# A change to a kernel

A Trainium2 kernel in raw Bass for eight cores. Each change is traced through the code before it is run; then its result is given, and at the end why.

## The inputs

From the reference program:

~~~python
kernel_name = 'mk_hybrid_d1_jaxref_1024_7cc195'
~~~

The reference program's inputs, by name, type and shape, before any split over the cores:

~~~text
L0_attn_a_x: float32 [8, 2048, 1024]
L0_attn_a_Wq: float32 [1024, 1024]
L0_attn_a_bq: float32 [1024]
L0_attn_a_Wk: float32 [1024, 1024]
L0_attn_a_bk: float32 [1024]
L0_attn_a_Wv: float32 [1024, 1024]
L0_attn_a_bv: float32 [1024]
L0_attn_b_Wq: float32 [1024, 1024]
L0_attn_b_Wk: float32 [1024, 1024]
L0_attn_b_Wv: float32 [1024, 1024]
L0_attn_b_gq: float32 [64]
L0_attn_b_gk: float32 [64]
L0_attn_b_Wo: float32 [1024, 1024]
L0_attn_b_bo: float32 [1024]
L0_attn_b_ln_w: float32 [1024]
L0_attn_b_ln_b: float32 [1024]
L0_ffn_Wg: float32 [1024, 8]
L0_ffn_A: float32 [8, 1024, 16]
L0_ffn_B: float32 [8, 16, 1024]
~~~

## The kernel

This version passes the check below. Parts that the changes do not touch are left out, as marked.

~~~python
from collections import namedtuple
import numpy as np
import concourse.bass as bass
import concourse.mybir as mybir
from concourse.bass_utils import run_bass_kernel_spmd
from concourse.ap import AP
F32 = mybir.dt.float32
BF16 = mybir.dt.bfloat16
AF = mybir.ActivationFunctionType
ALU = mybir.AluOpType
AX = mybir.AxisListType
D = 1024
DC = 8
H = 16
HP = 8
HD = 64
NE = 8
NR = 16
T = 2048
TC = 16
THRESH = 0.29514
SHARP = 15.0
EPS = 1e-5
AWN = NE * NR + NE
XS = 5
def Sems(nc, stage, names):
    return namedtuple(stage, names)(*[nc.alloc_semaphore(f"{stage}_{n}")
                                      for n in names.split()])
def build_core():
    nc = bass.Bass("TRN2", target_bir_lowering=False)
    dram = {"x": nc.dram_tensor("x", [T, D], F32, kind="ExternalInput")}
    for nm, shp in [("aWq", [D, D]), ("aWk", [D, D]), ("aWv", [D, D]),
# ... lines 33 to 37 left out
        dram[nm] = nc.dram_tensor(nm, shp, F32, kind="ExternalInput")
    dy = nc.dram_tensor("y", [T, D], F32, kind="ExternalOutput")
    dskew = nc.dram_tensor("skew", [128 * 2177], BF16, kind="Internal")
    ds3 = nc.dram_tensor("s3", [3 * D], BF16, kind="Internal")
    drn = nc.dram_tensor("rn", [24 * 4096], F32, kind="Internal")
    dxb1 = nc.dram_tensor("xb1", [T, D], F32, kind="Internal")
    def xrows(dt_, tc):
        return dt_.ap()[128 * tc:128 * (tc + 1), :]
    ones_row = nc.alloc_sbuf_tensor([1, 512], BF16)
    ones_col = nc.alloc_sbuf_tensor([128, 1], BF16)
    ident = nc.alloc_sbuf_tensor([128, 128], BF16)
    E2rep = nc.alloc_sbuf_tensor([128, 128], BF16)
    identf = nc.alloc_sbuf_tensor([128, 128], F32)
    lnwc = nc.alloc_sbuf_tensor([128, DC], F32)
    lnbc = nc.alloc_sbuf_tensor([128, DC], F32)
    lnbh = nc.alloc_sbuf_tensor([128, DC], BF16)
    qkb = nc.alloc_sbuf_tensor([128, 2 * DC], F32)
    mhalf = nc.alloc_sbuf_tensor([128, 1], F32)
    mvB = nc.alloc_sbuf_tensor([128, 2 * TC], F32)
    mvC = nc.alloc_sbuf_tensor([128, 2 * TC], F32)
    mvD = nc.alloc_sbuf_tensor([128, 2 * TC], F32)
    veps = nc.alloc_sbuf_tensor([128, TC], F32)
    rsB = nc.alloc_sbuf_tensor([128, TC], F32)
    nmB = nc.alloc_sbuf_tensor([128, TC], F32)
    rsD = nc.alloc_sbuf_tensor([128, TC], F32)
    nmD = nc.alloc_sbuf_tensor([128, TC], F32)
    w2C = nc.alloc_sbuf_tensor([128, 2 * TC], F32)
    r2C = nc.alloc_sbuf_tensor([128, 2 * TC], F32)
    nmC = nc.alloc_sbuf_tensor([128, TC], F32)
    swC = nc.alloc_sbuf_tensor([128, TC], F32)
    cfac = nc.alloc_sbuf_tensor([128, TC], F32)
    m8 = nc.alloc_sbuf_tensor([128, 2 * 8], F32)
    nsum = nc.alloc_sbuf_tensor([128, 2], F32)
    sg8 = nc.alloc_sbuf_tensor([128, 2 * 8], F32)
    cw8 = nc.alloc_sbuf_tensor([128, 2 * 8], F32)
    AW = nc.alloc_sbuf_tensor([128, DC * AWN], BF16)
    B_all = nc.alloc_sbuf_tensor([128, D], BF16)
    gq2rep = nc.alloc_sbuf_tensor([128, 128], BF16)
    E2C = nc.alloc_sbuf_tensor([128, 2], F32)
    E2b = nc.alloc_sbuf_tensor([128, 2], BF16)
    rr = nc.alloc_sbuf_tensor([128, 2 * 32], F32)
    graw = nc.alloc_sbuf_tensor([128, 32], F32)
    gat = nc.alloc_sbuf_tensor([128, 32], F32)
    rT = nc.alloc_sbuf_tensor([32, 2 * 128], F32)
    gk2 = nc.alloc_sbuf_tensor([128, 2], BF16)
    gcol = nc.alloc_sbuf_tensor([128, 2], F32)
    usumb = nc.alloc_sbuf_tensor([128, DC], BF16)
    bqcol = nc.alloc_sbuf_tensor([128, DC], BF16)
    ntok = nc.alloc_sbuf_tensor([1, 1], BF16)
    st6 = nc.alloc_sbuf_tensor([128, 2 * 12], F32)
    scf1 = nc.alloc_sbuf_tensor([128, 1024], F32)
    scb1 = nc.alloc_sbuf_tensor([128, 1024], BF16)
    xt = nc.alloc_sbuf_tensor([128, XS * 1024], F32)
    brow = nc.alloc_sbuf_tensor([1, D], BF16)
    Wb0 = nc.alloc_sbuf_tensor([128, DC * 1024], BF16)
    fmA = nc.alloc_sbuf_tensor([128, DC * T], BF16)
    act2 = nc.alloc_sbuf_tensor([128, TC * 1024], BF16)
    Wb1 = nc.alloc_sbuf_tensor([128, DC * 1024], BF16)
    act1 = nc.alloc_sbuf_tensor([128, TC * 1024], BF16)
    act3 = nc.alloc_sbuf_tensor([128, TC * 1024], BF16)
    colT = act2
    RB = AP(xt.ap().tensor, 0, [[XS * 1024, 128], [1, 2048]]).bitcast(BF16)
# ... lines 100 to 105 left out
    def salloc(shape, dt_):
        g_ = nc.sbuf_tensor(shape, dt_)
        open_.append(g_)
        handle = g_.__enter__()
        return handle
    def sfree_all():
        while open_:
            open_.pop().__exit__(None, None, None)
# ... lines 114 to 125 left out
    gqs = scf1[:, 0:512]
# ... lines 127 to 131 left out
    pA = nc.alloc_psum_tensor([128, 1024], F32)
    pB = nc.alloc_psum_tensor([128, 1024], F32)
    pP1 = nc.alloc_psum_tensor([128, 1024], F32)
    pP2 = nc.alloc_psum_tensor([128, 1024], F32)
# ... lines 136 to 142 left out
    def psab(i):
        return pA if i % 2 == 0 else pB
    SROW = ((pA, 0), (pB, 0), (pP1, 0), (pP2, 0), (pA, 0), (pA, 512), (pB, 0), (pB, 512))
    def s_psum(r):
        ps, o = SROW[r]
        return ps[:, o:o + 1024 - 128 * r]
    def s_row(r):
        return act2[:, 1024 * r + 128 * r:1024 * (r + 1)]
    def s_left(r):
        return AP(act2.ap().tensor, 1024 * (r + 1) + 128 * r,
                  [[TC * 1024, 128], [1024, 7 - r], [1, 128]])
    def l_psum(r):
        o = 1024 * (r % 2)
        return pEb[:, o:o + 128 * (7 - r)]
    def prow(j):
        return act2[:, 8192 + 1024 * j:8192 + 1024 * (j + 1)]
    def wq_psum(g):
        o = 1024 * (g % 2)
        return (pAb if g % 4 < 2 else pBb)[:, o:o + 1024]
    def rotated(ic, nn):
        a = (512 * nn - 128 * ic) % 1024
        w = min(512, 1024 - a)
        return ((0, a, w),) if w == 512 else ((0, a, w), (w, 0, 512 - w))
    def block_at(b):
        if b < 16:
            hp, q = b // 2, b % 2
        else:
            hp, q = b % HP, 2 + (b - 16) // HP
        return hp, T * hp + 512 * q
    JOBS = [jb for hp in range(HP) for jb in (("K", hp), ("A", hp))]
    JOBS += [("B", hp) for hp in range(HP)]
    NJ = len(JOBS)
    CHUNKS = [(j, c) for j in range(NJ) for c in range(4 if JOBS[j][0] == "K" else 2)]
    NCH = len(CHUNKS)
    END = [sum(4 if kind == "K" else 2 for kind, _ in JOBS[:j + 1]) for j in range(NJ)]
    PRE = END[JOBS.index(("K", 2))]
    JPRE = 4
    def job_tiles(j):
        return 16 if JOBS[j][0] == "K" else 8
    def job_ended(n):
        return [j for j in range(JPRE, NJ) if END[j] == n]
    def chunk_dst(n):
        j, c = CHUNKS[n]
        kind, hp = JOBS[j]
        o = T * hp + 512 * c + (1024 if kind == "B" else 0)
        return (act3 if kind == "K" else act2)[:, o:o + 512]
    def chunk_bias(n):
        kind, hp = JOBS[CHUNKS[n][0]]
        return qkb[:, hp:hp + 1] if kind == "K" else qkb[:, DC + hp:DC + hp + 1]
    def chunk_sq(n):
        return sqb[:, 512 * (n % 8):512 * (n % 8) + 512]
    def chunk_ps(n):
        if n >= PRE:
            return pP2[:, 0:512]
        return psab(n // 2)[:, 512 * (n % 2):512 * (n % 2) + 512]
    def chunk_rb(n):
        j, c = CHUNKS[n]
        o = 512 * c + (0 if JOBS[j][0] == "K" else 2048)
        return Rb[:, o:o + 512]
    SUMMED = [JPRE + sum(5 * (END[j] - PRE) + 4 < i for j in range(JPRE, NJ))
              for i in range(TC * 32)]
    TURNED = [(i > 1) + (i > 3) + 2 + sum(5 * (END[j] - PRE + 3) + 1 < i
                                          for j in range(JPRE, NJ))
              for i in range(TC * 32)]
    SCALED = {0: 2, 4: 3, 8: 4, 12: 5, 16: 6}
    SCALED.update({2 * TC * hp: END[JOBS.index(("A", hp))] for hp in range(1, HP)})
    SCALED.update({TC * (2 * HP + hp): END[JOBS.index(("B", hp))] for hp in range(HP)})
    KIN = 12
    WO_STEPS = {3: (0, 1, 2), 4: (3, 4, 5), 5: (6,), 6: (7, 8),
                8: (0, 1), 9: (2, 3), 10: (4, 5), 11: (6, 7, 8)}
    def d_tp(k):
        return pTb[:, 1024:2048] if k < KIN else pEb[:, 0:1024]
    def d_h(k):
        return (pP2 if k < KIN else pP1)[:, 512:512 + AWN]
    def d_w(k):
        return (pTb if k < KIN else pEb)[:, 1536:1664]
    su = Sems(nc, "setup", "v id pool g gq0 gq1 gk0 gk1")
    wl = Sems(nc, "wload", "aWk aWv aWq abk abv bvb abq bWv bWo bbo")
    wf = Sems(nc, "wfold", "lw lb bb ld0 ld1 fold copy mm acc")
# ... lines 222 to 231 left out
    FFSEM = "st rt app tp xe hm gd gs hw tw we om oe"
    ffB = Sems(nc, "ffB", FFSEM + " st0 st1 st2 st3 st4")
    lnC = Sems(nc, "lnC", "st rt app mm ev")
    bv = Sems(nc, "bv", "mm ev")
    pr = Sems(nc, "prep", "pj sq ce sp ss cl rt tr te wr rk rq nm vs")
    at = Sems(nc, "att", "al sg av gm ge ev")
# ... lines 238 to 243 left out
    def xrow(k):
        return xt[:, 1024 * (k % XS):1024 * (k % XS) + 1024]
    def xdslot(k):
        return k % 3 if k < TC - 1 else 3
    def xdrow(k):
        return xrow(2 + k % 3) if k < TC - 1 else xrow(0)
    def half(buf, k, n=1024):
        return buf[:, n * (k % 2):n * (k % 2) + n]
    def pool_prog(g):
        n = 0
        def fence(instr):
            nonlocal n
            n += 1
            instr.then_inc(su.g, 1)
            g.wait_ge(su.g, n)
        ordered = 0
        def in_order(instr):
            nonlocal ordered
            ordered += 1
            instr.then_inc(su.pool, 1)
            g.wait_ge(su.pool, ordered)
        def wload(dst, name, sem):
            g.dma_start(
                out=dst[:, 0:DC * 1024].rearrange("p (ch e) -> p ch e", ch=DC),
                in_=AP(dram[name], 0,
                       [[1024, 128], [128 * 1024, DC], [1, 1024]])).then_inc(sem, 16)
        def bload(name, sem, row=brow):
            g.dma_start(out=row[0:1, 0:D],
                        in_=dram[name].ap()[None, :]).then_inc(sem, 16)
        def norm_root(st, rt, mv, rs_, nm_, k):
            g.wait_ge(st, k + 1)
            in_order(g.tensor_scalar(veps[:, k:k + 1], mv[:, 2 * k + 1:2 * k + 2], EPS,
                                     None, ALU.add))
            in_order(g.tensor_tensor(rs_[:, k:k + 1], veps[:, k:k + 1], mhalf[:],
                                     ALU.pow))
            g.tensor_scalar(nm_[:, k:k + 1], mv[:, 2 * k:2 * k + 1], -1.0,
                            rs_[:, k:k + 1], ALU.mult, ALU.mult).then_inc(rt, 1)
# ... lines 281 to 286 left out
        g.affine_select(out=ident[:], in_=ident[:],
                        compare_op=ALU.not_equal, fill=1.0, base=0,
                        pattern=[[-1, 128]], channel_multiplier=1).then_inc(su.id, 1)
        for k in range(TC):
            norm_root(lnA.st, lnA.rt, mvB, rsB, nmB, k)
# ... lines 292 to 296 left out
        g.dma_start(out=bqcol[:], in_=AP(dram["abq"], 0, [[1, 128], [128, DC]]),
                    allow_slow_non_contiguous=True).then_inc(wl.abq, 16)
        g.wait_ge(lnA.us, 1)
        s0, s1 = scf2[:, 256:384], scf2[:, 384:512]
# ... lines 301 to 314 left out
        g.dma_start(out=gcol[0:64, 0:1],
                    in_=dram["bgq"].ap()[:, None]).then_inc(su.gq0, 16)
        g.dma_start(out=gcol[64:128, 0:1],
                    in_=dram["bgq"].ap()[:, None]).then_inc(su.gq1, 16)
        g.dma_start(out=gcol[0:64, 1:2],
                    in_=dram["bgk"].ap()[:, None]).then_inc(su.gk0, 16)
        g.dma_start(out=gcol[64:128, 1:2],
                    in_=dram["bgk"].ap()[:, None]).then_inc(su.gk1, 16)
        g.wait_ge(su.gq0, 16)
        g.wait_ge(su.gq1, 16)
        fence(g.tensor_scalar(gq2rep[:], E2rep[:], gcol[:, 0:1], None, ALU.mult))
        g.wait_ge(su.gk0, 16)
        g.wait_ge(su.gk1, 16)
        fence(g.tensor_scalar(gk2[:], E2C[:], gcol[:, 1:2], None, ALU.mult))
        assert n == SETUP_G
        g.dma_start(out=lnwc[:], in_=AP(dram["blnw"], 0, [[1, 128], [128, DC]]),
                    allow_slow_non_contiguous=True
                    ).then_inc(wf.lw, 16)
        g.dma_start(out=lnbc[:], in_=AP(dram["blnb"], 0, [[1, 128], [128, DC]]),
                    allow_slow_non_contiguous=True
                    ).then_inc(wf.lb, 16)
        g.wait_ge(wf.lb, 16)
        g.tensor_copy(lnbh[:], lnbc[:]).then_inc(wf.bb, 1)
        g.dma_start(out=AP(AW.ap().tensor, NE * NR, [[DC * AWN, 128], [AWN, DC], [1, NE]]),
                    in_=AP(dram["fWg"], 0, [[NE, 128], [128 * NE, DC], [1, NE]])
# ... lines 340 to 364 left out
        g.wait_ge(gh.mm, 1)
        g.wait_ge(wf.lw, 16)
        for it in range(TC + 1):
            if it < TC:
# ... lines 369 to 371 left out
            if it < TC:
                dc = it % DC
                dst = Wb1 if it < DC else Wb0
                g.wait_ge((wf.ld0, wf.ld1)[it % 2], 16 * (it // 2 + 1))
                g.tensor_scalar(dst[:, 1024 * dc:1024 * (dc + 1)], half(wst, it),
                                lnwc[:, dc:dc + 1], None, ALU.mult).then_inc(wf.fold, 1)
                if it >= 2:
                    g.wait_ge(wf.mm, it - 1)
                g.tensor_copy(half(wub, it), half(wst, it)).then_inc(wf.copy, 1)
        def job_root(j):
            m = 2 * job_tiles(j)
            g.wait_ge(pr.cl, j + 1)
            v_ = half(rr, j, 32)[:, 0:m]
            root = g.tensor_tensor(v_, v_, AP(mhalf.ap().tensor, 0, [[1, 128], [0, m]]),
# ... lines 386 to 396 left out
        def v_scale(hp):
            if hp == 0:
                g.wait_ge(bv.ev, 2 * TC)
            vv = AP(act1.ap().tensor, 128 * hp,
                    [[TC * 1024, 128], [1024, TC], [64, 2], [1, 64]])
            gb = AP(gat.ap().tensor, 0, [[32, 128], [2, TC], [1, 2], [0, 64]])
            g.tensor_tensor(vv, vv, gb, ALU.mult).then_inc(pr.vs, 1)
        def square(n):
            g.wait_ge(pr.ce, n - PRE + 1)
            g.wait_ge(pr.ss, CHUNKS[n - 8][0] + 1)
            g.tensor_tensor(chunk_sq(n), chunk_dst(n), chunk_dst(n), ALU.mult
                            ).then_inc(pr.sp, 1)
# ... lines 409 to 412 left out
        for n in range(PRE, NCH + 2):
# ... lines 414 to 419 left out
            if n == END[JOBS.index(("K", HP - 1))]:
                g.wait_ge(pr.pj, n)
                wload(Wb1, "bWo", wl.bWo)
                bload("bbo", wl.bbo)
        for k in range(TC):
            norm_root(ffD.st, ffD.rt, mvD, rsD, nmD, k)
    SETUP_G = 15
    def sync_prog(y):
# ... lines 428 to 447 left out
        def load_x(k):
            if k >= XS:
                y.wait_ge(ffB_st[k % XS], 16 * (k // XS))
                y.wait_ge(lnC.app, k - XS + 1)
            else:
                y.wait_ge(lnA.app, TC)
            y.dma_start(out=xrow(k), in_=xrows(dram["x"], k)).then_inc(ao_ld[k % XS], 16)
        def load_w(i):
            if i >= 2:
                y.wait_ge(wf.fold, i - 1)
                y.wait_ge(wf.copy, i - 1)
            y.dma_start(out=half(wst, i),
                        in_=AP(dram["bWk" if i < DC else "bWq"], 128 * 1024 * (i % DC),
                               [[1024, 128], [1, 1024]])
                        ).then_inc((wf.ld0, wf.ld1)[i % 2], 16)
        for k in range(XS):
            load_x(k)
        for i in range(2):
            load_w(i)
        for it in range(TC + 3):
            if it >= 3:
                k = it - 3
                y.wait_ge(ffB.oe, k + 1)
                y.dma_start(out=xrows(dxb1, k), in_=xrow(k)).then_inc(ffB_st[k % XS], 16)
            if it + 2 < TC:
# ... lines 473 to 475 left out
        def load_x1(k):
            if k == TC - 1:
                y.wait_ge(at.av, 32 * TC)
            elif k >= 3:
                y.wait_ge(ffD_st[k % 3], 16 * (k // 3))
            else:
                y.wait_ge(ffB_st[2 + k], 48)
                y.wait_ge(pr.nm, NCH if k == 2 else END[JOBS.index(("K", HP - 1))])
            y.dma_start(out=xdrow(k), in_=xrows(dxb1, k)).then_inc(ffD_ld[xdslot(k)], 16)
        def store_y(k):
            y.wait_ge(ffD.oe, 2 * (k + 1))
            y.dma_start(out=xrows(dy, k), in_=xdrow(k)).then_inc(ffD_st[xdslot(k)], 16)
# ... lines 488 to 490 left out
        for j in range(NJ):
            key, w = JOBS[j][0] == "K", 128 * job_tiles(j)
            y.wait_ge(pr.te, j + 1)
            y.dma_start(out=AP(drn, 4096 * j, [[128, 2 * job_tiles(j)], [1, 128]]),
                        in_=half(rT, j, 128)[0:2 * job_tiles(j), :]).then_inc(pr.wr, 16)
            y.wait_ge(pr.wr, 16 * (j + 1))
            if j >= 2:
                prev = j - 2 if j < 2 * HP else j - 1
                y.wait_ge(pr.nm, max(END[prev], 6))
            o = 0 if key else 2048
            for a in range(2):
# ... lines 502 to 517 left out
    def tensor_prog(t):
        def norm_tp(app, k, buf, done, ps):
            t.wait_ge(app, k + 1)
            xs = half(buf, k)
            for j in range(8):
                mm = t.transpose(ps[:, 128 * j:128 * (j + 1)],
                                 xs[:, 128 * j:128 * (j + 1)], ident[:])
            mm.then_inc(done, 1)
        def by_columns(ps, lhsT, rhs, start, stop):
            for h in range(2):
                mm = t.matmul(ps[64 * h:64 * h + 64, :], lhsT[:, 64 * h:64 * h + 64], rhs,
                              start=start, stop=stop)
            return mm
        def ffn_h_mm(k, ps, dc, mul):
            xs = half(xaT, k)
            return mul(ps, xs[:, 128 * dc:128 * (dc + 1)],
                       AW[:, AWN * dc:AWN * (dc + 1)],
                       start=(dc == 0), stop=(dc == DC - 1))
        def ffn_h(ff, k, ps):
            t.wait_ge(ff.xe, k + 1)
            for dc in range(DC):
                mm = ffn_h_mm(k, ps, dc, t.matmul)
            mm.then_inc(ff.hm, 1)
        def ffn_tw(ff, k, ps):
            t.wait_ge(ff.hw, k + 1)
            t.transpose(ps, half(hwb, k, 128), ident[:]).then_inc(ff.tw, 1)
        def ffn_o_mm(k, ps, nn, mul):
            return mul(ps, half(hwT, k, 128), B_all[:, 512 * nn:512 * (nn + 1)],
                       start=True, stop=True)
        def ffn_o(ff, k):
            t.wait_ge(ff.we, k + 1)
            if k >= 1:
                t.wait_ge(ff.oe, k)
            ffn_o_mm(k, pP1[:, 0:512], 0, t.matmul)
            ffn_o_mm(k, pP1[:, 512:1024], 1, t.matmul).then_inc(ff.om, 1)
        def s_mm(r, k):
            xa_ = act1[:, 1024 * k:1024 * (k + 1)]
            ps, w = s_psum(r), 1024 - 128 * r
            for a in range(0, w, 512):
                e = min(a + 512, w)
                mm = t.matmul(ps[:, a:e], xa_[:, 128 * r:128 * (r + 1)],
                              xa_[:, 128 * r + a:128 * r + e],
                              start=(k == 0), stop=(k == TC - 1))
            return mm
        t.wait_ge(su.id, 1)
        for k in range(TC):
            t.wait_ge(lnA.app, k + 1)
# ... lines 565 to 575 left out
        def s_rows(*rows):
            for k in range(TC):
                for r in rows:
                    mm = s_mm(r, k)
            mm.then_inc(sg.row, 1)
        def s_lefts(r):
            ps = l_psum(r)
            for i in range(r + 1, DC):
                mm = t.transpose(ps[:, 128 * (i - r - 1):128 * (i - r)],
                                 act2[:, 1024 * r + 128 * i:1024 * r + 128 * (i + 1)],
                                 ident[:])
            mm.then_inc(sg.left, 1)
        def p_rows(j):
            if j >= 2:
                t.wait_ge(gp.ev, j - 1)
            for i in range(DC):
                for nn in range(2):
                    mm = t.matmul(psab(j)[:, 512 * nn:512 * (nn + 1)],
                                  act2[:, 1024 * i + 128 * j:1024 * i + 128 * (j + 1)],
                                  Wb0[:, 1024 * i + 512 * nn:1024 * i + 512 * (nn + 1)],
                                  start=(i == 0), stop=(i == DC - 1))
            mm.then_inc(gp.mm, 1)
# ... lines 598 to 630 left out
        t.wait_ge(wl.abv, 16)
        t.wait_ge(su.v, 1)
        for nn in range(2):
            for j in range(DC):
# ... lines 635 to 673 left out
        t.matmul(pP1[0:1, 512:1024], ones_col[:], rdb[:, 512:1024],
                 start=True, stop=True).then_inc(sk.mm, 1)
        t.wait_ge(sk.circ, 16)
        t.wait_ge(wl.abq, 16)
        t.wait_ge(gp.lev, 1)
        t.wait_ge(su.g, SETUP_G)
        t.wait_ge(wq.ea, 4)
        t.wait_ge(wq.ev, 4)
# ... lines 682 to 725 left out
        def bias_cols(i):
            t.wait_ge(wf.copy, i + 1)
            t.wait_ge(ffB.we, i + 1)
            dc = i % DC
            ws = half(wub, i)
            for ec in range(DC):
                mm = t.matmul(pCol[:, ec:ec + 1], ws[:, 128 * ec:128 * (ec + 1)],
                              lnbh[:, dc:dc + 1], start=True, stop=True)
            mm.then_inc(wf.mm, 1)
        def chunk(n, part=range(DC)):
            kind, hp = JOBS[CHUNKS[n][0]]
            W_ = Wb1 if kind == "K" else Wb0
            if part[0] == 0:
                if n == 0:
                    t.wait_ge(wf.fold, 8)
                    t.wait_ge(ao.ev, TC)
                elif n == 2:
                    t.wait_ge(bv.ev, 2 * TC)
                    t.wait_ge(lnC.ev, TC)
                    t.wait_ge(wf.fold, 16)
                elif n > PRE:
                    t.wait_ge(pr.ce, n - PRE)
                elif 4 <= n < PRE:
                    t.wait_ge(pr.sq, n - 3)
            c = CHUNKS[n][1] + (2 if kind == "B" else 0)
            for dc in part:
                mm = (t.matmul if n < PRE else by_columns)(
                    chunk_ps(n), W_[:, 1024 * dc + 128 * hp:1024 * dc + 128 * (hp + 1)],
                    fmA[:, T * dc + 512 * c:T * dc + 512 * (c + 1)],
                    start=(dc == 0), stop=(dc == DC - 1))
            if part[-1] == DC - 1:
                mm.then_inc(pr.pj, 1)
        def bank_free(sums, turns, gates):
            t.wait_ge(pr.cl, sums)
            t.wait_ge(pr.te, turns)
            if gates:
                t.wait_ge(at.ge, gates)
        def job_sums(j, turns, gates):
            kind, hp = JOBS[j]
            if j == 0:
                t.wait_ge(su.g, SETUP_G)
                t.wait_ge(ffB.we, TC)
                t.wait_ge(wf.acc, 2 * DC)
            else:
                bank_free(j, turns, gates)
            if END[j] <= PRE:
                t.wait_ge(pr.sq, END[j])
            else:
                t.wait_ge(pr.sp, END[j] - PRE)
            n0 = END[j] - job_tiles(j) // 4
            for tc in range(job_tiles(j)):
                n = n0 + tc // 4
                tok = slice(128 * (tc % 4), 128 * (tc % 4) + 128)
                mm = t.matmul(pP2[:, 512 + 2 * tc:512 + 2 * tc + 2], chunk_sq(n)[:, tok],
                              E2b[:, 0:2], start=True, stop=True)
                if kind == "K":
                    mm = t.matmul(pP2[:, 544 + 2 * tc:544 + 2 * tc + 2],
                                  chunk_dst(n)[:, tok], gk2[:, 0:2],
                                  start=True, stop=True)
            mm.then_inc(pr.ss, 1)
        def job_turn(j, sums, gates):
            bank_free(sums, j, gates)
            t.wait_ge(pr.rt, j + 1)
            t.matmul(pP2[0:32, 640:768], half(rr, j, 32), identf[:], start=True, stop=True
                     ).then_inc(pr.tr, 1)
        t.wait_ge(fw.wg, 16)
        t.wait_ge(fw.wa, 16 * DC)
        t.wait_ge(fw.wb, 16)
        t.wait_ge(wl.bWv, 16)
        t.wait_ge(wf.bb, 1)
        for it in range(TC + 3):
            if 1 <= it <= TC:
                if it >= 3:
                    t.wait_ge(lnC.ev, it - 2)
                norm_tp(ffB.app, it - 1, xab, ffB.tp, pTb)
            if it < TC:
                aout(it)
            if 1 <= it <= TC:
                if it >= 2:
                    t.wait_ge(wf.acc, it - 1)
                ffn_h(ffB, it - 1, pH)
            if it >= 3:
                v_proj(it - 3, 0)
            if it == TC + 1:
                chunk(0)
                chunk(1)
            if 2 <= it <= TC + 1:
                t.wait_ge(ffB.xe, min(it, TC))
                norm_tp(lnC.app, it - 2, xnb, lnC.mm, pTb)
            if 1 <= it <= TC:
                ffn_tw(ffB, it - 1, pW)
            if it >= 3:
                v_proj(it - 3, 1)
            if 1 <= it <= TC:
                bias_cols(it - 1)
                ffn_o(ffB, it - 1)
        chunk(2)
        chunk(3)
        chunk(4)
        job_sums(0, 0, 0)
        chunk(5)
        chunk(6)
        job_sums(1, 0, 0)
        chunk(7)
        chunk(8)
        job_turn(0, 2, 0)
        chunk(9)
        job_turn(1, 2, 0)
        chunk(10)
        job_sums(2, 2, 0)
        chunk(11)
        chunk(12)
        job_sums(3, 2, 0)
        for n in range(13, PRE):
            chunk(n)
        def kq_step(i):
            m, r = i // 5, i % 5
            gates = (i + 4) // TC
            if i in (1, 3):
                job_turn(2 + i // 2, 4, gates)
            if r < 4 and PRE + m < NCH:
                chunk(PRE + m, range(2 * r, 2 * r + 2))
            if r == 4:
                for j in job_ended(PRE + m):
                    job_sums(j, TURNED[i], gates)
            if r == 1:
                for j in job_ended(PRE + m - 3):
                    job_turn(j, SUMMED[i], gates)
        def scores(i):
            b, sc = i // TC, i % TC
            hp, q0 = block_at(b)
            ps = psab(i)
            if i in SCALED:
                t.wait_ge(pr.nm, SCALED[i])
            for a in range(2):
                mm = t.matmul(ps[:, 512 * a:512 * (a + 1)],
                              act3[64 * a:64 * a + 64,
                                   T * hp + 128 * sc:T * hp + 128 * (sc + 1)],
                              act2[64 * a:64 * a + 64, q0:q0 + 512],
                              start=True, stop=True)
            mm.then_inc(at.al, 1)
        def key_sums(i):
            b, sc = i // TC, i % TC
            hp, _ = block_at(b)
            if sc == 0 and b >= 2:
                t.wait_ge(at.ev, b - 1)
            for a in range(2):
                mm = t.matmul(pP1[64 * a:64 * a + 64, 512 * (b % 2):512 * (b % 2) + 512],
                              act1[:, 1024 * sc + 128 * hp + 64 * a:
                                   1024 * sc + 128 * hp + 64 * (a + 1)],
                              RB[:, 1024 * (i % 4) + 512 * a:
                                 1024 * (i % 4) + 512 * (a + 1)],
                              start=(sc == 0), stop=(sc == TC - 1))
            mm.then_inc(at.av, 1)
        def gate_q(b):
            _, q0 = block_at(b)
            if b <= 2 * HP:
                bank_free(SUMMED[TC * b + 12], TURNED[TC * b + 12], b)
            else:
                t.wait_ge(at.ge, b)
            if b >= 17:
                t.wait_ge(ffD.we, min(b - 16, KIN))
            if b > 16 + KIN:
                t.wait_ge(ffD.oe, 2 * KIN)
            by_columns(pP2[:, 512:1024], gq2rep, act2[:, q0:q0 + 512],
                       start=True, stop=True).then_inc(at.gm, 1)
        def wo_mm(f, j, ps):
            tc, nn = f // 2, f % 2
            if j < HP:
                return (by_columns if tc < KIN else t.matmul)(
                    ps, colT[:, T * j + 128 * tc:T * j + 128 * (tc + 1)],
                    Wb1[:, 1024 * j + 512 * nn:1024 * j + 512 * (nn + 1)],
                    start=(j == 0), stop=False)
            return (by_columns if tc < KIN else t.matmul)(
                ps, ones_row[0:1, 0:128], brow[0:1, 512 * nn:512 * (nn + 1)],
                start=False, stop=True)
        t.wait_ge(ffB.oe, TC)
        t.wait_ge(pr.sq, PRE)
        for i in range(32 * TC + 2):
            if i >= 2:
                t.wait_ge(at.sg, i - 1)
            if i < 32 * TC:
                scores(i)
            if i >= 2 and (i - 2) % (2 * TC) == 0 and i < 2 * TC * HP:
                t.wait_ge(pr.vs, i // (2 * TC) + 1)
            if i >= 2:
                key_sums(i - 2)
            b, sc = i // TC, i % TC
            if sc == 11 and b < 32:
                gate_q(b)
            if b <= 16:
                kq_step(i)
            if b < 16 or b == 32:
                continue
            w, k = b - 16, b - 17
            if w < KIN and sc in (3, 8):
                f = 2 * w + (sc == 8)
                t.wait_ge(wo.ev, f)
                if sc == 3 and k >= 1:
                    t.wait_ge(ffD.oe, 2 * k)
                if sc == 3 and w == 0:
                    t.wait_ge(pr.ce, NCH - PRE)
                    t.wait_ge(at.ev, 16)
                    t.wait_ge(wl.bWo, 16)
                    t.wait_ge(wl.bbo, 16)
                if sc == 3 and w == 8:
                    t.wait_ge(at.ev, 24)
            if w < KIN and sc in WO_STEPS:
                for j in WO_STEPS[sc]:
                    mm = wo_mm(2 * w + (sc >= 8), j, pP2[:, 0:512])
                    if j == HP:
                        mm.then_inc(wo.mm, 1)
            if 0 <= k < KIN:
                if sc == 2:
                    if k >= 1:
                        t.wait_ge(ffD.oe, 2 * k)
                    t.wait_ge(at.ge, b)
                    norm_tp(ffD.app, k, xab, ffD.tp, d_tp(k))
                elif sc == 5:
# ... lines 945 to 953 left out
                elif sc == 13:
                    t.wait_ge(ffD.we, k + 1)
                    t.wait_ge(wo.ev, 2 * min(w + 1, KIN))
                    ffn_o_mm(k, pP2[:, 0:512], 0, by_columns).then_inc(ffD.om, 1)
                elif sc == 14:
                    t.wait_ge(at.ge, b + 1)
                    ffn_o_mm(k, pP2[:, 512:1024], 1, by_columns).then_inc(ffD.om, 1)
        def wo_tile(w):
            for f in (2 * w, 2 * w + 1):
                if w >= KIN + 2:
                    t.wait_ge(wo.ev, f - 3)
                ps = psab(w)[:, 512 * (f % 2):512 * (f % 2) + 512]
                for j in range(HP):
                    wo_mm(f, j, ps)
                wo_mm(f, HP, ps).then_inc(wo.mm, 1)
        def tail_tp(k):
            if k > KIN:
                t.wait_ge(ffD.xe, k)
            norm_tp(ffD.app, k, xab, ffD.tp, d_tp(k))
        def tail_h(k):
            if k > KIN:
                t.wait_ge(ffD.we, k)
            ffn_h(ffD, k, d_h(k))
        def tail_o(k):
            t.wait_ge(ffD.we, k + 1)
            t.wait_ge(ffD.oe, 2 * k)
            for nn in range(2):
                ffn_o_mm(k, pP2[:, 512 * nn:512 * (nn + 1)], nn, t.matmul
                         ).then_inc(ffD.om, 1)
        t.wait_ge(at.sg, 32 * TC)
        t.wait_ge(at.ev, 32)
        t.wait_ge(at.ge, 32)
        wo_tile(12)
        wo_tile(13)
# ... lines 988 to 1000 left out
    def vector_prog(v):
        v.memset(ones_row[:], 1.0)
        v.memset(ntok[:], float(T))
        v.memset(ones_col[:], 1.0).then_inc(su.v, 1)
        def row_stats(xv, mv, k, sem):
            st = half(st6, k, 12)
            v.bn_stats(st[:, 0:6], xv[:, 0:512])
            v.bn_stats(st[:, 6:12], xv[:, 512:1024])
            v.drain()
            v.bn_aggr(mv[:, 2 * k:2 * k + 2], st).then_inc(sem, 1)
        def gate_top(ff, k, ps):
            v.wait_ge(ff.hm, k + 1)
            m = half(m8, k, 8)
            v.max(m, ps[:, NE * NR:AWN])
            v.drain()
            v.scalar_tensor_tensor(nsum[:, k % 2:k % 2 + 1], m[:, 0:1], -1.0, m[:, 1:2],
                                   ALU.mult, ALU.subtract).then_inc(ff.gd, 1)
# ... lines 1018 to 1029 left out
        def gate_tp(ff, k, ps, out_per_tile):
            v.wait_ge(ff.tw, k + 1)
            if k >= 2:
                v.wait_ge(ff.om, out_per_tile * (k - 1))
            v.tensor_copy(half(hwT, k, 128), ps).then_inc(ff.we, 1)
        def ffn_add(ff, k, xv):
            v.wait_ge(ff.om, k + 1)
            v.tensor_tensor(xv, pP1[:], xv, ALU.add).then_inc(ff.oe, 1)
        def evict(dst, ps, mm, n, ev):
            v.wait_ge(mm, n)
            v.tensor_copy(dst, ps).then_inc(ev, 1)
# ... lines 1041 to 1054 left out
        def s_evict(r, n):
            evict(s_row(r), s_psum(r), sg.row, n, sg.ev)
        def l_evict(r):
            v.wait_ge(sg.left, r + 1)
            v.tensor_copy(s_left(r), l_psum(r).rearrange("p (i q) -> p i q", q=128)
                          ).then_inc(sg.ev, 1)
        def p_evict(j):
            v.wait_ge(gp.mm, j + 1)
            v.scalar_tensor_tensor(prow(j), bvb[:], usum[:, j:j + 1], psab(j)[:],
                                   ALU.mult, ALU.add).then_inc(gp.ev, 1)
# ... lines 1065 to 1081 left out
        for it in range(TC + 1):
# ... lines 1083 to 1092 left out
            if it >= 1:
                gate_apply(ffB, it - 1, pH)
                gate_tp(ffB, it - 1, pW, 1)
                i = it - 1
                qv = qkb[:, DC * (i // DC):DC * (i // DC) + DC]
                v.wait_ge(wf.mm, i + 1)
                if i % DC == 0:
                    v.tensor_copy(qv, pCol).then_inc(wf.acc, 1)
                else:
                    v.tensor_tensor(qv, pCol, qv, ALU.add).then_inc(wf.acc, 1)
                ffn_add(ffB, it - 1, xrow(it - 1))
                v.drain()
                row_stats(xrow(it - 1), mvC, it - 1, lnC.st)
        def job_clamp(j):
            m = job_tiles(j)
            v.wait_ge(pr.ss, j + 1)
            if j >= 2:
                v.wait_ge(pr.tr, j - 1)
            if JOBS[j][0] == "K":
                if j >= 2:
                    v.wait_ge(pr.vs, j // 2)
                v.tensor_copy(graw[:], pP2[:, 544:576])
            v.tensor_scalar(AP(rr.ap().tensor, 32 * (j % 2), [[64, 128], [1, m], [m, 2]]),
                            pP2[:, 512:512 + 2 * m].rearrange("p (t a) -> p t a", a=2),
                            1e-24, None, ALU.max).then_inc(pr.cl, 1)
        def job_evict(j):
            v.wait_ge(pr.tr, j + 1)
            if j >= 2:
                v.wait_ge(pr.wr, 16 * (j - 1))
            v.tensor_copy(half(rT, j, 128), pP2[0:32, 640:768]).then_inc(pr.te, 1)
        def chunk_scale(n):
            j = CHUNKS[n][0]
            if JOBS[j][0] == "K":
                v.wait_ge(pr.rk, 32 * (j // 2 + 1))
            else:
                v.wait_ge(pr.rq, 32 * (j // 2 + 1 if j < 2 * HP else j - HP + 1))
            v.tensor_tensor(chunk_dst(n), chunk_dst(n), chunk_rb(n), ALU.mult
                            ).then_inc(pr.nm, 1)
        def job_scale(j):
            for n in range(END[j] - job_tiles(j) // 4, END[j]):
                chunk_scale(n)
        def kq_step(i):
            m, r = i // 5, i % 5
            if r == 4 and PRE + m < NCH:
                v.wait_ge(pr.pj, PRE + m + 1)
                v.tensor_scalar(chunk_dst(PRE + m), pP2[:, 0:512], chunk_bias(PRE + m),
                                None, ALU.add).then_inc(pr.ce, 1)
            if r == 0:
                for j in job_ended(PRE + m - 1):
                    job_clamp(j)
            if i in (2, 4):
                job_evict(2 + i // 4)
            if i in (15, 17):
                job_scale(2 + i // 17)
            if r == 2:
                for j in job_ended(PRE + m - 3):
                    job_evict(j)
                for j in job_ended(PRE + m - 5):
                    job_scale(j)
        job_clamp(0)
        job_clamp(1)
        job_evict(0)
        job_evict(1)
        job_clamp(2)
        job_clamp(3)
        for n in (0, 4, 1, 2, 3, 5):
            chunk_scale(n)
        def wo_add(f):
            w, nn = f // 2, f % 2
            ps = pP2[:, 0:512] if w < KIN else psab(w)[:, 512 * nn:512 * (nn + 1)]
            v.wait_ge(wo.mm, f + 1)
            if nn == 0:
                v.wait_ge(ffD_ld[xdslot(w)], 16 * (w // 3 + 1) if w < TC - 1 else 16)
            xv = xdrow(w)[:, 512 * nn:512 * (nn + 1)]
            v.tensor_tensor(xv, ps, xv, ALU.add).then_inc(wo.ev, 1)
        def d_apply(k):
            v.wait_ge(ffD.rt, k + 1)
            if k >= 2:
                v.wait_ge(ffD.tp, k - 1)
            v.tensor_scalar(half(xab, k), xdrow(k), mvD[:, 2 * k:2 * k + 1],
                            rsD[:, k:k + 1], ALU.subtract, ALU.mult).then_inc(ffD.app, 1)
        def d_tp_copy(k):
            v.wait_ge(ffD.tp, k + 1)
            if k >= 2:
                v.wait_ge(ffD.hm, k - 1)
            v.tensor_copy(half(xaT, k), d_tp(k)).then_inc(ffD.xe, 1)
        def d_add(k, nn):
            xv = xdrow(k)[:, 512 * nn:512 * (nn + 1)]
            v.wait_ge(ffD.om, 2 * k + nn + 1)
            v.tensor_tensor(xv, pP2[:, 512 * nn:512 * (nn + 1)], xv, ALU.add
                            ).then_inc(ffD.oe, 1)
        def gated_sums(b):
            _, o = block_at(b)
            v.wait_ge(at.av, TC * (b + 1))
            v.drain()
            v.tensor_tensor(colT[:, o:o + 512], pP1[:, 512 * (b % 2):512 * (b % 2) + 512],
                            gqs, ALU.mult).then_inc(at.ev, 1)
            v.drain()
        for i in range(16 * TC):
            b, sc = i // TC, i % TC
            if sc == 2 and b >= 1:
                gated_sums(b - 1)
            if sc == 12:
                v.wait_ge(at.gm, b + 1)
                v.tensor_copy(gqs, pP2[:, 512:1024]).then_inc(at.ge, 1)
            kq_step(i)
        for b in range(16, 32):
            w, k = b - 16, b - 17
            if b == 16:
                for i in range(16 * TC, 16 * TC + 5):
                    kq_step(i)
            if 0 <= k < KIN:
                d_apply(k)
            if b >= 1:
# ... lines 1207 to 1215 left out
            if 0 <= k < KIN:
                gate_apply(ffD, k, d_h(k))
                gate_tp(ffD, k, d_w(k), 2)
            v.wait_ge(at.gm, b + 1)
            v.tensor_copy(gqs, pP2[:, 512:1024]).then_inc(at.ge, 1)
            if 0 <= w < KIN:
                wo_add(2 * w + 1)
# ... lines 1223 to 1228 left out
        def wo_tile(w):
            wo_add(2 * w)
            wo_add(2 * w + 1)
        def tile_stats(w):
            v.drain()
            row_stats(xdrow(w), mvD, w, ffD.st)
# ... lines 1235 to 1253 left out
    def scalar_prog(s):
        def row_apply(ff_rt, k, xv, buf, free, rs_, nm_, app):
            s.wait_ge(ff_rt, k + 1)
            if k >= 2:
                s.wait_ge(free, k - 1)
            s.activation(half(buf, k), xv, AF.Identity, bias=nm_, scale=rs_
                         ).then_inc(app, 1)
        def row_tp(ff, k, ps):
            s.wait_ge(ff.tp, k + 1)
            if k >= 2:
                s.wait_ge(ff.hm, k - 1)
            s.activation(half(xaT, k), ps, AF.Copy).then_inc(ff.xe, 1)
        def gate_sig(ff, k, ps):
            s.wait_ge(ff.gd, k + 1)
            s.activation(half(sg8, k, 8), ps[:, NE * NR:AWN], AF.Sigmoid,
                         bias=nsum[:, k % 2:k % 2 + 1], scale=2.0).then_inc(ff.gs, 1)
# ... lines 1270 to 1282 left out
        def s_evict(r, n):
            s.wait_ge(sg.row, n)
            s.activation(s_row(r), s_psum(r), AF.Copy).then_inc(sg.ea, 1)
        def l_evict(r):
            s.wait_ge(sg.left, r + 1)
            s.activation(s_left(r), l_psum(r).rearrange("p (i q) -> p i q", q=128),
                         AF.Copy).then_inc(sg.ea, 1)
        def evict(dst, ps, mm, n, ev):
            s.wait_ge(mm, n)
            s.activation(dst, ps, AF.Copy).then_inc(ev, 1)
# ... lines 1293 to 1307 left out
        def v_evict(k, nn):
            s.wait_ge(bv.mm, 2 * k + nn + 1)
            s.activation(act1[:, 1024 * k + 512 * nn:1024 * k + 512 * (nn + 1)],
                         pB[:, 512 * nn:512 * (nn + 1)], AF.Copy,
                         scale=cfac[:, k:k + 1]).then_inc(bv.ev, 1)
        for it in range(TC + 3):
# ... lines 1314 to 1333 left out
            if it >= 3:
                v_evict(it - 3, 1)
        s.wait_ge(wf.acc, 2 * DC)
        for n in range(PRE):
            s.wait_ge(pr.pj, n + 1)
            if n >= 8:
                s.wait_ge(pr.ss, CHUNKS[n - 8][0] + 1)
# ... lines 1341 to 1343 left out
        s.wait_ge(lnC.app, TC)
        s.wait_ge(ffB.st0, 64)
        s.wait_ge(ffB.st1, 48)
        for i in range(32 * TC):
            s.wait_ge(at.al, i + 1)
            if i >= 4:
                s.wait_ge(at.av, i - 3)
            s.activation(RB[:, 1024 * (i % 4):1024 * (i % 4) + 1024], psab(i)[:],
                         AF.Sigmoid, bias=-THRESH * SHARP, scale=SHARP
                         ).then_inc(at.sg, 1)
            b, sc = i // TC, i % TC
            if sc == 8 and 17 <= b < 17 + KIN:
                gate_sig(ffD, b - 17, d_h(b - 17))
        def d_apply(k):
            row_apply(ffD.rt, k, xdrow(k), xab, ffD.tp, rsD[:, k:k + 1], nmD[:, k:k + 1],
                      ffD.app)
# ... lines 1360 to 1367 left out
        def _(t):
            tensor_prog(t)
        @block.vector
        def _(v):
            vector_prog(v)
        @block.scalar
        def _(s):
            scalar_prog(s)
        @block.gpsimd
        def _(g):
            pool_prog(g)
        @block.sync
        def _(y):
            sync_prog(y)
    return nc
_IN_MAP = [
# ... lines 1384 to 1392 left out
def kernel(**inputs):
    B = inputs["L0_attn_a_x"].shape[0]
# ... lines 1395 to 1407 left out
~~~

## The check

Each version is built for the chip and then run in the instruction-level simulator with its race detector on. The run must end, and the outputs must be finite and agree with the reference within bounds. A version can fail by a data race, a semaphore race, a deadlock, NaN or inf, wrong values, a read of memory that it has not written, or a refusal by the build. The simulator fills memory that was never written with NaN and refuses most reads of bytes that still belong to an earlier tile. The race detector takes semaphore waits and drains, with what follows from them, as order. Queue order serves between TensorE's matmuls and transposes, except in the row-tile case below; on another engine it does not order a compute instruction's write after an earlier compute instruction's read, whatever the distance. It also counts as data races, when nothing orders them, two engines on one PSUM bank and 32-partition quadrant, reads included; two matmuls from different row tiles of one tiling mode into one bank and quadrant; and two Pool instructions in which different Q7 cores both read or both write the same 16 partitions, the cores being counted from each operand's start partition. A wait on an engine's compute instruction covers its earlier compute instructions. Most reads of SBUF or PSUM bytes last written under another tensor's name are refused, padding included.

## Change 1, to the kernel above

~~~diff
--- before.py
+++ after.py
@@ -191,19 +191,35 @@
         return qkb[:, hp:hp + 1] if kind == "K" else qkb[:, DC + hp:DC + hp + 1]
     def chunk_sq(n):
         return sqb[:, 512 * (n % 8):512 * (n % 8) + 512]
+    def fill_bank(m):
+        return pP2[:, 512 * (m % 2):512 * (m % 2) + 512]
     def chunk_ps(n):
         if n >= PRE:
-            return pP2[:, 0:512]
+            return fill_bank(n - PRE)
         return psab(n // 2)[:, 512 * (n % 2):512 * (n % 2) + 512]
     def chunk_rb(n):
         j, c = CHUNKS[n]
         o = 512 * c + (0 if JOBS[j][0] == "K" else 2048)
         return Rb[:, o:o + 512]
-    SUMMED = [JPRE + sum(5 * (END[j] - PRE) + 4 < i for j in range(JPRE, NJ))
-              for i in range(TC * 32)]
-    TURNED = [(i > 1) + (i > 3) + 2 + sum(5 * (END[j] - PRE + 3) + 1 < i
-                                          for j in range(JPRE, NJ))
-              for i in range(TC * 32)]
+    CHUNK_MM = ((0, 1), (2,), (3, 4), (5,), (6, 7))
+    SUM_AT = {j: 5 * (END[j] - PRE + 1) + 2 for j in range(JPRE, NJ)}
+    TURN_AT = {2: 1, 3: 3}
+    TURN_AT.update({j: 5 * (END[j] - PRE + 3) + 2 for j in range(JPRE, NJ)})
+    SCALE_AT = {2: 16, 3: 18}
+    SCALE_AT.update({j: 5 * (END[j] - PRE + 5) + 3 for j in range(JPRE, NJ)})
+    def gate_step(b):
+        if b >= 2 * HP:
+            return TC * b + 11
+        steps = range(TC * b + 4, TC * b + 14)
+        free = [i for i in steps if i % 5 == 2 and i not in SUM_AT.values()
+                and i not in TURN_AT.values()]
+        free += [i for i in steps if i % 5 == 3 and i - 1 in TURN_AT.values()]
+        return free[0]
+    GATE_AT = [gate_step(b) for b in range(4 * HP)]
+    def other_bank(i):
+        return fill_bank(i // 5 + 1) if i < 2 * HP * TC + 5 else fill_bank(1)
+    def before(at, i):
+        return sum(a < i for a in at)
     SCALED = {0: 2, 4: 3, 8: 4, 12: 5, 16: 6}
     SCALED.update({2 * TC * hp: END[JOBS.index(("A", hp))] for hp in range(1, HP)})
     SCALED.update({TC * (2 * HP + hp): END[JOBS.index(("B", hp))] for hp in range(HP)})
@@ -743,8 +759,10 @@
                     t.wait_ge(bv.ev, 2 * TC)
                     t.wait_ge(lnC.ev, TC)
                     t.wait_ge(wf.fold, 16)
-                elif n > PRE:
-                    t.wait_ge(pr.ce, n - PRE)
+                elif n >= PRE:
+                    if n >= PRE + 2:
+                        t.wait_ge(pr.ce, n - PRE - 1)
+                    bank_free(5 * (n - PRE))
                 elif 4 <= n < PRE:
                     t.wait_ge(pr.sq, n - 3)
             c = CHUNKS[n][1] + (2 if kind == "B" else 0)
@@ -755,19 +773,17 @@
                     start=(dc == 0), stop=(dc == DC - 1))
             if part[-1] == DC - 1:
                 mm.then_inc(pr.pj, 1)
-        def bank_free(sums, turns, gates):
-            t.wait_ge(pr.cl, sums)
-            t.wait_ge(pr.te, turns)
-            if gates:
-                t.wait_ge(at.ge, gates)
-        def job_sums(j, turns, gates):
+        def bank_free(i):
+            t.wait_ge(pr.cl, JPRE + before(SUM_AT.values(), i))
+            t.wait_ge(pr.te, 2 + before(TURN_AT.values(), i))
+            if i > GATE_AT[0]:
+                t.wait_ge(at.ge, before(GATE_AT, i))
+        def other_free(i):
+            if i >= 5:
+                t.wait_ge(pr.ce, min(i // 5, NCH - PRE))
+            bank_free(i)
+        def job_sums(j, ps):
             kind, hp = JOBS[j]
-            if j == 0:
-                t.wait_ge(su.g, SETUP_G)
-                t.wait_ge(ffB.we, TC)
-                t.wait_ge(wf.acc, 2 * DC)
-            else:
-                bank_free(j, turns, gates)
             if END[j] <= PRE:
                 t.wait_ge(pr.sq, END[j])
             else:
@@ -776,17 +792,16 @@
             for tc in range(job_tiles(j)):
                 n = n0 + tc // 4
                 tok = slice(128 * (tc % 4), 128 * (tc % 4) + 128)
-                mm = t.matmul(pP2[:, 512 + 2 * tc:512 + 2 * tc + 2], chunk_sq(n)[:, tok],
+                mm = t.matmul(ps[:, 2 * tc:2 * tc + 2], chunk_sq(n)[:, tok],
                               E2b[:, 0:2], start=True, stop=True)
                 if kind == "K":
-                    mm = t.matmul(pP2[:, 544 + 2 * tc:544 + 2 * tc + 2],
+                    mm = t.matmul(ps[:, 32 + 2 * tc:32 + 2 * tc + 2],
                                   chunk_dst(n)[:, tok], gk2[:, 0:2],
                                   start=True, stop=True)
             mm.then_inc(pr.ss, 1)
-        def job_turn(j, sums, gates):
-            bank_free(sums, j, gates)
+        def job_turn(j, ps):
             t.wait_ge(pr.rt, j + 1)
-            t.matmul(pP2[0:32, 640:768], half(rr, j, 32), identf[:], start=True, stop=True
+            t.matmul(ps[0:32, 128:256], half(rr, j, 32), identf[:], start=True, stop=True
                      ).then_inc(pr.tr, 1)
         t.wait_ge(fw.wg, 16)
         t.wait_ge(fw.wa, 16 * DC)
@@ -822,35 +837,42 @@
         chunk(2)
         chunk(3)
         chunk(4)
-        job_sums(0, 0, 0)
+        t.wait_ge(su.g, SETUP_G)
+        t.wait_ge(ffB.we, TC)
+        t.wait_ge(wf.acc, 2 * DC)
+        job_sums(0, fill_bank(1))
         chunk(5)
         chunk(6)
-        job_sums(1, 0, 0)
+        t.wait_ge(pr.cl, 1)
+        job_sums(1, fill_bank(1))
         chunk(7)
         chunk(8)
-        job_turn(0, 2, 0)
+        t.wait_ge(pr.cl, 2)
+        job_turn(0, fill_bank(1))
         chunk(9)
-        job_turn(1, 2, 0)
+        t.wait_ge(pr.te, 1)
+        job_turn(1, fill_bank(1))
         chunk(10)
-        job_sums(2, 2, 0)
+        t.wait_ge(pr.te, 2)
+        job_sums(2, fill_bank(1))
         chunk(11)
         chunk(12)
-        job_sums(3, 2, 0)
+        t.wait_ge(pr.cl, 3)
+        job_sums(3, fill_bank(1))
         for n in range(13, PRE):
             chunk(n)
         def kq_step(i):
             m, r = i // 5, i % 5
-            gates = (i + 4) // TC
-            if i in (1, 3):
-                job_turn(2 + i // 2, 4, gates)
-            if r < 4 and PRE + m < NCH:
-                chunk(PRE + m, range(2 * r, 2 * r + 2))
-            if r == 4:
-                for j in job_ended(PRE + m):
-                    job_sums(j, TURNED[i], gates)
-            if r == 1:
-                for j in job_ended(PRE + m - 3):
-                    job_turn(j, SUMMED[i], gates)
+            for j in range(JPRE, NJ):
+                if SUM_AT[j] == i:
+                    other_free(i)
+                    job_sums(j, other_bank(i))
+            for j in range(2, NJ):
+                if TURN_AT[j] == i:
+                    other_free(i)
+                    job_turn(j, other_bank(i))
+            if PRE + m < NCH:
+                chunk(PRE + m, CHUNK_MM[r])
         def scores(i):
             b, sc = i // TC, i % TC
             hp, q0 = block_at(b)
@@ -880,14 +902,14 @@
         def gate_q(b):
             _, q0 = block_at(b)
             if b <= 2 * HP:
-                bank_free(SUMMED[TC * b + 12], TURNED[TC * b + 12], b)
+                other_free(GATE_AT[b])
             else:
                 t.wait_ge(at.ge, b)
             if b >= 17:
                 t.wait_ge(ffD.we, min(b - 16, KIN))
             if b > 16 + KIN:
                 t.wait_ge(ffD.oe, 2 * KIN)
-            by_columns(pP2[:, 512:1024], gq2rep, act2[:, q0:q0 + 512],
+            by_columns(other_bank(GATE_AT[b]), gq2rep, act2[:, q0:q0 + 512],
                        start=True, stop=True).then_inc(at.gm, 1)
         def wo_mm(f, j, ps):
             tc, nn = f // 2, f % 2
@@ -911,7 +933,7 @@
             if i >= 2:
                 key_sums(i - 2)
             b, sc = i // TC, i % TC
-            if sc == 11 and b < 32:
+            if b < 32 and i == GATE_AT[b]:
                 gate_q(b)
             if b <= 16:
                 kq_step(i)
@@ -925,6 +947,8 @@
                     t.wait_ge(ffD.oe, 2 * k)
                 if sc == 3 and w == 0:
                     t.wait_ge(pr.ce, NCH - PRE)
+                    t.wait_ge(pr.cl, NJ)
+                    t.wait_ge(pr.te, NJ)
                     t.wait_ge(at.ev, 16)
                     t.wait_ge(wl.bWo, 16)
                     t.wait_ge(wl.bbo, 16)
@@ -1105,21 +1129,23 @@
                 row_stats(xrow(it - 1), mvC, it - 1, lnC.st)
         def job_clamp(j):
             m = job_tiles(j)
+            ps = other_bank(SUM_AT[j]) if j >= JPRE else fill_bank(1)
             v.wait_ge(pr.ss, j + 1)
             if j >= 2:
                 v.wait_ge(pr.tr, j - 1)
             if JOBS[j][0] == "K":
                 if j >= 2:
                     v.wait_ge(pr.vs, j // 2)
-                v.tensor_copy(graw[:], pP2[:, 544:576])
+                v.tensor_copy(graw[:], ps[:, 32:64])
             v.tensor_scalar(AP(rr.ap().tensor, 32 * (j % 2), [[64, 128], [1, m], [m, 2]]),
-                            pP2[:, 512:512 + 2 * m].rearrange("p (t a) -> p t a", a=2),
+                            ps[:, 0:2 * m].rearrange("p (t a) -> p t a", a=2),
                             1e-24, None, ALU.max).then_inc(pr.cl, 1)
         def job_evict(j):
             v.wait_ge(pr.tr, j + 1)
             if j >= 2:
                 v.wait_ge(pr.wr, 16 * (j - 1))
-            v.tensor_copy(half(rT, j, 128), pP2[0:32, 640:768]).then_inc(pr.te, 1)
+            ps = other_bank(TURN_AT[j]) if j >= 2 else fill_bank(1)
+            v.tensor_copy(half(rT, j, 128), ps[0:32, 128:256]).then_inc(pr.te, 1)
         def chunk_scale(n):
             j = CHUNKS[n][0]
             if JOBS[j][0] == "K":
@@ -1132,22 +1158,18 @@
             for n in range(END[j] - job_tiles(j) // 4, END[j]):
                 chunk_scale(n)
         def kq_step(i):
-            m, r = i // 5, i % 5
-            if r == 4 and PRE + m < NCH:
-                v.wait_ge(pr.pj, PRE + m + 1)
-                v.tensor_scalar(chunk_dst(PRE + m), pP2[:, 0:512], chunk_bias(PRE + m),
+            n = PRE + i // 5 - 1
+            if i % 5 == 0 and PRE <= n < NCH:
+                v.wait_ge(pr.pj, n + 1)
+                v.tensor_scalar(chunk_dst(n), chunk_ps(n), chunk_bias(n),
                                 None, ALU.add).then_inc(pr.ce, 1)
-            if r == 0:
-                for j in job_ended(PRE + m - 1):
+            for j in range(JPRE, NJ):
+                if SUM_AT[j] == i - 1:
                     job_clamp(j)
-            if i in (2, 4):
-                job_evict(2 + i // 4)
-            if i in (15, 17):
-                job_scale(2 + i // 17)
-            if r == 2:
-                for j in job_ended(PRE + m - 3):
+            for j in range(2, NJ):
+                if TURN_AT[j] == i - 1:
                     job_evict(j)
-                for j in job_ended(PRE + m - 5):
+                if SCALE_AT[j] == i:
                     job_scale(j)
         job_clamp(0)
         job_clamp(1)
@@ -1192,9 +1214,9 @@
             b, sc = i // TC, i % TC
             if sc == 2 and b >= 1:
                 gated_sums(b - 1)
-            if sc == 12:
+            if i == GATE_AT[b] + 1:
                 v.wait_ge(at.gm, b + 1)
-                v.tensor_copy(gqs, pP2[:, 512:1024]).then_inc(at.ge, 1)
+                v.tensor_copy(gqs, other_bank(GATE_AT[b])).then_inc(at.ge, 1)
             kq_step(i)
         for b in range(16, 32):
             w, k = b - 16, b - 17
~~~

### Trace

1. The hunks, in order.
- Helpers: `fill_bank(m)` picks one of the two 2 KiB banks of `pP2`. `chunk_ps` alternates them. The tables `CHUNK_MM`, `SUM_AT`, `TURN_AT`, `SCALE_AT`, `GATE_AT`, and `other_bank`, `before` replace `SUMMED` and `TURNED`.
- `chunk`: for `n >= PRE` it waits `pr.ce` one chunk less, plus `bank_free(5*(n-PRE))`.
- `bank_free`, `other_free`, `job_sums`, `job_turn`: the waits on `pr.cl`, `pr.te`, `at.ge`, `pr.ce` are recomputed, and the PSUM operand becomes a parameter.
- Prologue: explicit waits around jobs 0 to 3, all in `fill_bank(1)`.
- TensorE `kq_step`: sums, turns, then part of a chunk. `gate_q` uses `other_bank(GATE_AT[b])`.
- Output projection: waits `pr.cl` and `pr.te` for `NJ`.
- Vector: `job_clamp`, `job_evict`, the gate copy and `kq_step` follow the new tables.

2. Constants. `JOBS` is K0, A0, K1, A1, ..., K7, A7, then B0 to B7, so `NJ` = 24. `END` is 4, 6, 10, 12, 16, 18, 22, 24, ..., 48, then 50, 52, ..., 64. `NCH` = 64. `PRE = END[4]` = 16 and `JPRE` = 4.
`SUM_AT[j]` = 5*(END-15)+2 gives j4: 7, j5: 17, j6: 37, j7: 47, and j23: 247.
`TURN_AT` gives j2: 1, j3: 3, j4: 5*3+2 = 17, j5: 27, j6: 47, j7: 57, and j23: 257.
Step 17 therefore holds both the sums of job 5 and the turn of job 4. Step 47 holds the sums of job 7 and the turn of job 6. This is kept for step 6.

3. Prologue. Are the sums and turns in bank 1 separated from their readers? `job_sums(1)` follows `t.wait_ge(pr.cl, 1)`, and turn 0 follows `pr.cl` 2. Turn 1 follows `pr.te` 1, sums 2 follow `pr.te` 2, and sums 3 follow `pr.cl` 3. Vector issues clamp 0, clamp 1, evict 0, evict 1, clamp 2, clamp 3, which matches these counts. Each Vector read of the bank is thus complete before the next TensorE write. The operands stay fp32 PSUM slices, with 64 columns for the sums and columns 128:256 for the turn, all inside 512.

4. First steps of the attention loop. Chunk 16 (i = 0) takes bank 0 and `bank_free(0)` waits `pr.cl` 4 and `pr.te` 2.
At i = 1, turn 2 goes to `other_bank(1)` = `fill_bank(1)` with the same waits. At i = 3, turn 3 waits `pr.te` 2 + 1 = 3, which Vector's evict 2 at its step 2 supplies.
At i = 5, chunk 17 takes bank 1 after `bank_free(5)`: `pr.te` 4, supplied by evict 3 at Vector step 4.
At i = 7, `other_free(7)` waits `pr.ce` 1, the evacuation of chunk 16, and the sums of job 4 use `fill_bank(2)`, bank 0. `END[4] <= PRE`, so the squares are covered by `pr.sq` 16.
At i = 10, chunk 18 takes bank 0: n = 18 waits `pr.ce` 1, and `bank_free(10)` waits `pr.cl` 5, clamp 4 at Vector step 8. These are ordered.

5. Gate. For b = 0 the steps are 4 to 13; 7 is in `SUM_AT` and 12 is free, so `GATE_AT[0]` = 12. `other_bank(12)` = `fill_bank(3)`, bank 1, while chunk 18 fills bank 0. `other_free(12)` waits `pr.ce` 2. Vector copies it at step 13. Chunk 19 at i = 15 waits `bank_free(15)`, where 15 > 12 and `before(GATE_AT, 15)` = 1, so `at.ge` 1. For b = 1 the steps are 20 to 29 and 22 is free, while 27 is turn 5. The gate's bank is ordered on both sides.

6. Step 17, where two writes share one bank. TensorE runs, from `kq_step(17)`:
- `SUM_AT[5] == 17`: `other_free(17)`, `job_sums(5, other_bank(17))`, with `other_bank(17)` = `fill_bank(4)`, bank 0. Its last matmul raises `pr.ss` to 6.
- `TURN_AT[4] == 17`: `other_free(17)`, `job_turn(4, other_bank(17))`, the same bank, writing `ps[0:32, 128:256]`, quadrant 0.

Between the two TensorE writes queue order suffices: both contract over 128 partitions, so they are not different row tiles. The columns are disjoint and every matmul is a single `start=True`, so the data survives.
Does Vector's read of the sums have order against the turn? At Vector step 18, `if SUM_AT[j] == i - 1: job_clamp(j)` runs clamp 5, which reads `ps[:, 0:16]` on all 128 partitions of bank 0.

7. The waits of clamp 5 are `v.wait_ge(pr.ss, j + 1)` = 6 and `v.wait_ge(pr.tr, j - 1)` = 4. Turn 4 is the fifth increment of `pr.tr`, so clamp 5 may start before it finishes. In the same Vector step, `job_evict(4)` waits `pr.tr` 5, but it comes after clamp 5.
The waits of turn 4, from the other side: `pr.ce` min(17//5, 48) = 3. `pr.cl` is 4 + `before(SUM_AT.values(), 17)`, where `a < i` counts only step 7, so 5. That covers clamp 4, and clamp 5 would be the sixth. `pr.te` is 2 + 2 = 4, `at.ge` is 1, and `pr.rt` is 5.

8. Could another path close it? `gated_sums(0)` precedes clamp 5 on Vector at i = 18 and waits `at.av` 16. The sixteenth is `key_sums(15)`, issued in TensorE iteration 17 ahead of `kq_step(17)`, so it says nothing of turn 4.
`pr.rt` 5 comes from `job_root(4)`, partly left out, whose printed gate is `g.wait_ge(pr.cl, j + 1)` = 5. Could Pool's hidden order put that root behind something after clamp 5? The next Vector increment that `square` waits on is `pr.ce` 4, at Vector step 20. It needs `pr.pj` 4, chunk 19, whose last part is issued in TensorE iteration 19, behind turn 4. Such an order would be a cycle, not a repair.
So clamp 5 and turn 4 are unordered on bank 0, partitions 0 to 31.

9. Do disjoint columns excuse this? The Trainium skill's PSUM page says a TensorE write and a VectorE read in one bank and 32-partition quadrant collide even at different addresses, and asks for semaphores by bank and quadrant. The check counts the same pair. In time they may also meet: clamp 5 waits only for the sums' completion while the turn is the next TensorE matmul.

10. The same pattern recurs at 47 (sums 7, turn 6), and at 247: sums 23 beside turn 22, since END 62 gives 5*49+2 = 247. It recurs wherever `END` grows by 2.

11. Remaining places. Liveness: step 17 on TensorE needs `pr.ce` 3, which Vector gives at step 15 from chunk 18, and gate 0 at TensorE 12; no cycle shows. Squares for sums 5 need `pr.sp` 2, chunks 16 and 17, evacuated at Vector 5 and 10.
The tail: turn 23 at 257 and evict at 258 lie within Vector's steps up to 260, and chunk 63 is evacuated at step 240. `SCALE_AT[23]` = 268 is beyond the printed `range(16 * TC, 16 * TC + 5)`; lines after it are left out and are not judged.
The projection in bank 0 now waits `pr.cl` and `pr.te` 24 and `pr.ce` 48, so its bank is free.

12. Weighing. No shape or operand is illegal and no earlier step of the loop shows a fault. The first fault is the PSUM bank conflict between `job_turn(4)` and `job_clamp(5)` at steps 17 and 18, unordered on every schedule. The detector is expected to report it before any value is compared.

Verdict before the run: it fails with a data race (chance of passing: 5 in 100).

### Result

The version failed with a data race.

~~~text
PsumBankConflict: PSUM bank conflict (core 0): DVE READ(pP2_108) and the earlier PE WRITE(pP2_108) both use PSUM bank 6, partitions 0-31, and nothing orders them: the earlier instruction is PE instruction #2383 and engine DVE is only synchronized with PE instructions through #2382.
Prior Instruction I-2908 :  PE Matmult out=[dt.float32@pP2_108_set+128:[[1024, 32], [1, 128]]] in=[dt.float32@identf_47_set:[[128, 128], [1, 128]], dt.float32@rr_75_set:[[64, 128], [1, 32]]] start_tensor_calc=True stop_tensor_calc=True tile_size=(128, 32) tile_position=(0, 0)  update:S[prep_tr]++1
Current Instruction I-8739 : DVE TensorScalarPtr out=[dt.float32@rr_75_set+32:[[64, 128], [1, 8], [8, 2]]] in=[dt.float32@pP2_108_set:[[1024, 128], [1, 16]], 0.000000000000000000000001] op0=AluOpType.max reverse0=False op1=AluOpType.bypass reverse1=False apply_transpose=False is_tensor_scalar_addr=False is_scalar_tensor_tensor=False is_tensor_tensor_scan=False negate_second_output=False  update:S[prep_cl]++1
  F
~~~

## Trying a fix

Step 7 found it: PE #2383 is turn 4, writing `pP2_108` columns 128:256, and the DVE read is clamp 5, synchronized through #2382, the last matmul of sums 5. The turn must precede the `pr.ss` increment; exchanging the two loops covers step 10's recurrences too.

~~~diff
--- before.py
+++ after.py
@@ -865,11 +865,15 @@
             m, r = i // 5, i % 5
             for j in range(JPRE, NJ):
+                if TURN_AT.get(j - 2) == i:
+                    other_free(i)
+                    job_turn(j - 2, other_bank(i))
+            for j in range(2, NJ):
+                if TURN_AT[j] == i and (j < JPRE - 2 or j >= NJ - 2):
+                    other_free(i)
+                    job_turn(j, other_bank(i))
+            for j in range(JPRE, NJ):
                 if SUM_AT[j] == i:
                     other_free(i)
                     job_sums(j, other_bank(i))
-            for j in range(2, NJ):
-                if TURN_AT[j] == i:
-                    other_free(i)
-                    job_turn(j, other_bank(i))
             if PRE + m < NCH:
                 chunk(PRE + m, CHUNK_MM[r])
~~~

TensorE now issues the turn before the sums, so the `pr.ss` count behind clamp 5 also covers turn 4, and the later eviction on Vector follows both writes. The exchange adds no wait: both jobs already had to finish step 17. `pr.rt` 5 needs `pr.cl` 5, not sums 5. The main risk is Pool's left-out order, or another fault in later steps that the first one hid; the printed counts show neither. Chance of passing: 85 in 100.

The patched version passed the check.

The run confirms that issuing turns before sums closes the fault; it was not run on a chip. The patch cures it and keeps both banks. `job_sums(5, ...)` now stands behind turn 4's `pr.rt` wait and its matmul. "The turn must precede the `pr.ss` increment" is too strict: a wait of turn 4 for `pr.cl` 6, or of clamp 5 for `pr.tr` 5, would also order the pair. The handed-in loops are a roundabout exchange: `TURN_AT.get(j - 2)` serves turns 2 to 21, the next loop 22 and 23.

## Why change 1 failed

The deciding rule is in the check and in the Trainium skill's PSUM page: two engines on one bank and quadrant collide, disjoint columns included.

Before the change, sums 5 ran at step 14 and turn 4 at step 16. There `SUMMED[16]` = 6 made the turn wait for clamp 5.

The turn is the next TensorE matmul, so the two accesses could also overlap on a chip; that was not run.

The trace in hindsight. The verdict before the run was right. Steps 6 and 7 decided it, with step 9 supplying the bank rule. Step 8 is false where it says "It needs `pr.pj` 4, chunk 19": `v.wait_ge(pr.pj, n + 1)` with n = 19 asks for 20. The ordering drawn from it still stands. Step 8 also reasoned around `job_root`, which is partly left out; the message settles that doubt, since nothing ordered the pair. Step 5 worked only gates 0 and 1, and step 11 left `SCALE_AT[23]` = 268 open. The failure settled neither; the patched version leaves these tables as they were and passed the check. Step 10 named repeats at 47 and 247. In the patched version turns 6 and 22 are still at those steps, but are issued ahead of sums 7 and 23.

To carry over. When waits are computed from step tables with a strict `a < i`, look for two entries on the same step that share a PSUM bank and a 32-partition quadrant. Check that the reader of the first is ordered before the second write, or that it waits for both writes.
